# A change to a kernel

A Trainium2 kernel in raw Bass. Each change is traced through the code before it is run; then its result is given, and at the end why.

## The inputs

From the reference program:

~~~python
kernel_name = 'mk_adj_resnorm_d1_adj_r2_e5d22d'
_drawn_inputs = setup_inputs
def setup_inputs(seed: int=0):
    np.random.seed(seed)
    _w = jnp.asarray
    def _rec_inputs():
        import jax
        import jax.numpy as jnp
        _gk = jax.random.key(seed)
        x = 0.0002141 + 1 * jax.random.normal(jax.random.fold_in(_gk, 1), (128, 64, 384), jnp.float32)
        _a = jax.random.bernoulli(jax.random.fold_in(_gk, 2), 0.125, (128, 64, 64))
        _a = jnp.logical_or(_a, jnp.swapaxes(_a, -1, -2))
        _a = jnp.logical_or(_a, jnp.eye(64, dtype=bool))
        adj = _a.astype(jnp.int32)
        return (x, adj)
    x, adj = _rec_inputs()
    def _L0_gnn_setup():
        import jax, jax.numpy as jnp
        import numpy as np
        B, S, HID, DEP, DS, NTYPES = (8, 128, 384, 64, 384, 45)
        NEG = -1000000000.0
        key = jax.random.key(seed)
        ks = jax.random.split(key, 10)
        sc = lambda fan_in: 1.0 / np.sqrt(fan_in)
        return {'h': jax.random.normal(ks[0], (B, S, HID), dtype=jnp.float32), 'dep_type_matrix': jax.random.randint(ks[1], (B, S, S), 0, NTYPES), 'dep_emb_table': jax.random.normal(ks[2], (NTYPES, DEP), dtype=jnp.float32), 'W1_w': jax.random.normal(ks[3], (HID + DEP, DS), dtype=jnp.float32) * sc(HID + DEP), 'W1_b': jnp.zeros((DS,), dtype=jnp.float32), 'W2_w': jax.random.normal(ks[4], (HID + DEP, DS), dtype=jnp.float32) * sc(HID + DEP), 'W2_b': jnp.zeros((DS,), dtype=jnp.float32), 'gcn_w': jax.random.normal(ks[5], (HID, HID), dtype=jnp.float32) * sc(HID), 'gcn_b': jnp.zeros((HID,), dtype=jnp.float32), 'Wo_w': jax.random.normal(ks[6], (DS, HID), dtype=jnp.float32) * sc(DS), 'Wo_b': jnp.zeros((HID,), dtype=jnp.float32)}
    _L0_gnn_all = _L0_gnn_setup()
    _L0_gnn_in = {k: v for k, v in _L0_gnn_all.items() if k in ('dep_emb_table', 'W1_w', 'W1_b', 'W2_w', 'W2_b', 'gcn_w', 'gcn_b', 'Wo_w', 'Wo_b')}
    del _L0_gnn_all
    return {'x': x, 'adj': adj, 'L0_gnn_dep_emb_table': _L0_gnn_in['dep_emb_table'], 'L0_gnn_W1_w': _L0_gnn_in['W1_w'], 'L0_gnn_W1_b': _L0_gnn_in['W1_b'], 'L0_gnn_W2_w': _L0_gnn_in['W2_w'], 'L0_gnn_W2_b': _L0_gnn_in['W2_b'], 'L0_gnn_gcn_w': _L0_gnn_in['gcn_w'], 'L0_gnn_gcn_b': _L0_gnn_in['gcn_b'], 'L0_gnn_Wo_w': _L0_gnn_in['Wo_w'], 'L0_gnn_Wo_b': _L0_gnn_in['Wo_b']}
def setup_inputs(seed=0):
    import zlib
    import numpy as np
    out = dict(_drawn_inputs(seed))
    spreads = {'L0_gnn_W1_b': (0.0, 0.1),
     'L0_gnn_W2_b': (0.0, 0.1),
     'L0_gnn_gcn_b': (0.0, 0.1),
     'L0_gnn_Wo_b': (0.0, 0.1)}
    factors = {}
    for name, (base, spread) in spreads.items():
        noise = np.random.default_rng([zlib.crc32(name.encode()), seed]).standard_normal(out[name].shape)
        drawn = base * np.exp(spread * noise) if base else spread * noise
        out[name] = jnp.asarray(drawn.astype(out[name].dtype))
    for name, factor in factors.items():
        out[name] = (out[name] * factor).astype(out[name].dtype)
    return out
~~~

## The kernel

This version passes the check below. Parts that the changes do not touch are left out, as marked.

~~~python
from contextlib import ExitStack
import concourse.bass as bass
from concourse import mybir
F32 = mybir.dt.float32
F32R = mybir.dt.float32r
I32 = mybir.dt.int32
ALU = mybir.AluOpType
ACT = mybir.ActivationFunctionType
AX_X = mybir.AxisListType.X
AX_XY = mybir.AxisListType.XY
P = 128
SQUARE = 32
NEG = 1.0e9
EPS = 1e-5
WARM_UP = 384, 384, 192
SHARE = 256
def gnn_layernorm_kernel(nc, x, x_t, adj, adj_t, edge, biases, w1_t, w2_t, gcn_w, wo_w, wo_b, out):
    HID, TOKENS = x_t.shape
    NODES = adj.shape[2]
    EDIM, NTYPES = edge.shape[0], edge.shape[1] - 2 * HID
    C = HID // P
    PAIRS = 4
    GT = PAIRS * P
    GROUPS = TOKENS // GT
    HALVES = PAIRS // 2
    MIX = PAIRS * NODES
    LAST = GROUPS - 1
    assert 2 * NODES == P and GROUPS % 2 == 0 and GROUPS >= 4
    x_rows = x.rearrange("b n d -> (b n) d").rearrange("(g q p) d -> g p q d", q=PAIRS, p=P)
    out_rows = out.rearrange("b n d -> (b n) d").rearrange("(g q p) d -> g p q d", q=PAIRS, p=P)
    xt_cols = x_t.rearrange("(c p) (g t) -> g p c t", p=P, t=GT)
    adj_rows = adj.rearrange("(g n e) i j -> g e i n j", e=2, n=PAIRS)
    x_pair = x.rearrange("b n d -> (b n) d").rearrange("(m p) d -> m p d", p=P)
# ... lines 34 to 37 left out
    with ExitStack() as ctx:
        def sb(name, shape, dt=F32):
            return ctx.enter_context(nc.sbuf_tensor(name, shape, dt))
        def sem(name):
            return ctx.enter_context(nc.semaphore(name))
        xt_hi = sb("xt_hi", [P, 2, C, GT], F32R)
        xt_lo = sb("xt_lo", [P, 2, C, GT], F32R)
        wo_hi = sb("wo_hi", [P, C, HID], F32R)
        wo_lo = sb("wo_lo", [P, C, HID], F32R)
        z_hi = sb("z_hi", [P, C, GT], F32R)
        z_lo = sb("z_lo", [P, C, GT], F32R)
        sb("gap0", [P, 48])
        m_hi = sb("m_hi", [P, C, HID], F32R)
        m_lo = sb("m_lo", [P, C, HID], F32R)
        hs_hi = sb("hs_hi", [P, C, GT], F32R)
        hs_lo = sb("hs_lo", [P, C, GT], F32R)
        gcn_hi = sb("gcn_hi", [P, C, HID], F32R)
        gcn_lo = sb("gcn_lo", [P, C, HID], F32R)
# ... lines 56 to 72 left out
        k_sb = sb("k_sb", [P, 1])
        xt_sb = sb("xt_sb", [P, 2, C, GT])
        x_sb = sb("x_sb", [P, 2, PAIRS, HID])
        adj_sb = sb("adj_sb", [P, 2, PAIRS, NODES], I32)
        neg_sb = sb("neg_sb", [P, 2, PAIRS, NODES])
        gt_sb = sb("gt_sb", [P, C, GT])
        less_sb = sb("less_sb", [P, C, GT])
        u_row = sb("u_row", [P, HID])
        xu_row = sb("xu_row", [P, PAIRS])
# ... lines 82 to 111 left out
        u_all = sb("u_all", [P, C, NTYPES])
        r_all = sb("r_all", [P, C, NTYPES])
        k_all = sb("k_all", [P, NTYPES])
        xu_sb = sb("xu_sb", [P, NTYPES])
        xr_sb = sb("xr_sb", [P, NTYPES])
        onehot = sb("onehot", [P, NODES, NTYPES])
        pick_u = sb("pick_u", [P, NODES])
        pick_r = sb("pick_r", [P, P])
        edges = sb("edges", [P, NODES])
        u_sb = sb("u_sb", [P, C])
        u_hi = sb("u_hi", [P, HID], F32R)
        u_lo = sb("u_lo", [P, HID], F32R)
        products = onehot[:].rearrange("p m t -> p (m t)")[:, 0:PAIRS * HID].rearrange("p (q d) -> p q d", d=HID)
        banks = ctx.enter_context(nc.psum_tensor("banks", [P, 8, 512], F32))
        bank = [banks[:, i, :] for i in range(8)]
        score = bank[0]
        SCORE0_BANK = bank[0], bank[7]
        GEMM_BANK = [bank[2], bank[3], bank[1]]
        PROJ_BANK = bank[4:7]
        PROJ1_BANK = bank[1:4]
        M_BANK = bank[4:7]
        U_BANK = bank[7]
        C_BANK = bank[3]
        C_WIDTH = 32
        WARM_BANK = bank[3]
        MIX_BANK = ((4, 4, 6), (5, 5, 7))
        BLOCKS = 0, 2, 1
        K_AT = C * NODES
        edge_loaded = [sem(f"edge_loaded{i}") for i in range(2)]
        emb_ready = sem("emb_ready")
        pair_zero = sem("pair_zero")
        bias_loaded = sem("bias_loaded")
        w12_loaded = [sem(f"w12_loaded{c}") for c in range(C)]
        gcn_loaded = sem("gcn_loaded")
        wob_loaded = sem("wob_loaded")
        wo_loaded = sem("wo_loaded")
        xt0_loaded = sem("xt0_loaded")
        xt_loaded = [sem(f"xt_loaded{i}") for i in range(2)]
        x_loaded = [sem(f"x_loaded{i}") for i in range(2)]
        y_loaded = [sem(f"y_loaded{i}") for i in range(2)]
        y_last_loaded = sem("y_last_loaded")
        adj_loaded = [sem(f"adj_loaded{i}") for i in range(2)]
        stored = [sem(f"stored{i}") for i in range(2)]
        max_zero = sem("max_zero")
        adjmax = sem("adjmax")
        rowmax_ready = sem("rowmax_ready")
        rowmax_mm = sem("rowmax_mm")
        allmax_ready = sem("allmax_ready")
        general_ready = sem("general_ready")
        ident_zero = sem("ident_zero")
        ident_ready = sem("ident_ready")
        warm_zero = sem("warm_zero")
        zero_column = sem("zero_column")
        attn_zero = sem("attn_zero")
        ones_ready = sem("ones_ready")
        c_mm = sem("c_mm")
        ngb_ready = sem("ngb_ready")
        c12_sb_ready = sem("c12_sb_ready")
        c2_ready = sem("c2_ready")
        c1_ready = sem("c1_ready")
        xt0_hi = sem("xt0_hi")
        xt0_lo = sem("xt0_lo")
        m_mm = sem("m_mm")
        m_hi_ready = sem("m_hi_ready")
        m_lo_ready = sem("m_lo_ready")
        rk_mm = sem("rk_mm")
        rk_ready = sem("rk_ready")
        gcn_hi_ready = sem("gcn_hi_ready")
        gcn_lo_ready = sem("gcn_lo_ready")
        u_mm = sem("u_mm")
        u_ready = sem("u_ready")
        u_sb_ready = sem("u_sb_ready")
        u_hi_ready = sem("u_hi_ready")
        u_diag_ready = sem("u_diag_ready")
        wo_hi_ready = sem("wo_hi_ready")
        wo_lo_ready = sem("wo_lo_ready")
        xhi = sem("xhi")
        xlo = sem("xlo")
        negm = sem("negm")
        xb = sem("xb")
        proj_mm = sem("proj_mm")
        gt_ready = sem("gt_ready")
        score_mm = sem("score_mm")
        gemm_mm = sem("gemm_mm")
        mix_part = sem("mix_part")
        xu_ready = sem("xu_ready")
        srow_ready = sem("srow_ready")
        score_half = sem("score_half")
        masked_half = sem("masked_half")
        masked = sem("masked")
        expd = sem("expd")
        normed = sem("normed")
        turned = sem("turned")
        at_ready = sem("at_ready")
        mix_begun = sem("mix_begun")
        mix_mm = sem("mix_mm")
        zhi = sem("zhi")
        zlo = sem("zlo")
        hshi = sem("hshi")
        less_ready = sem("less_ready")
        hslo = sem("hslo")
        out_mm = sem("out_mm")
        added = sem("added")
        statd = sem("statd")
        aggrd = sem("aggrd")
        veps_ready = sem("veps_ready")
        rstd_ready = sem("rstd_ready")
        y_ready = sem("y_ready")
        nmr_ready = sem("nmr_ready")
        y_end = sem("y_end")
        veps_end = sem("veps_end")
        nmean_ready = sem("nmean_ready")
        centred = sem("centred")
        tail_ready = sem("tail_ready")
        kinds_ready = sem("kinds_ready")
        zero_ready = sem("zero_ready")
        c_all_mm = sem("c_all_mm")
        c_all_ready = sem("c_all_ready")
        c12_ready = sem("c12_ready")
        tables_mm = sem("tables_mm")
        tables_ready = sem("tables_ready")
        pair_xt_loaded = sem("pair_xt_loaded")
        pair_x_loaded = sem("pair_x_loaded")
# ... lines 235 to 254 left out
        def is_general(eng):
            eng.wait_ge(general_ready, 1)
            return eng.value_load(general[0:1, 0:1], min_val=0, max_val=1) > 0
        def f32(ap):
            return ap.bitcast(F32)
        def out_bank(g, q):
            if static(g, LAST - 2) and HALVES <= q:
                return bank[(3, 2)[q - HALVES]]
            if static(g, LAST - 1):
                return bank[(3, 1, 6, 7)[q]]
            if static(g, LAST):
                return bank[(3, 1, 2, 4)[q]]
            return bank[(1, 2, 3, 1)[q]]
        def gemm_bank(g):
            return [bank[2], bank[4], bank[5]] if static(g, LAST) else GEMM_BANK
        def column(g, q):
            return q + PAIRS * max(g - (LAST - 2), 0) if isinstance(g, int) else q
        def y_home(g, slot):
            if static(g, LAST):
                return xt_sb[:, 0].rearrange("p c t -> p (c t)").rearrange("p (q d) -> p q d", d=HID)
            return y_sb[:, slot]
        def hs_home(g):
            return (xt_hi[:, 0], xt_lo[:, 0]) if static(g, LAST - 1) else (hs_hi, hs_lo)
        def mixed(f):
            at, b0, b1 = MIX * (f % 2), MIX_BANK[0][f], MIX_BANK[1][f]
            halves = banks[:, b0:b1 + 1, at:at + MIX]
            return halves.rearrange("p h (q n) -> p h q n", n=NODES)
        def by_graph(row):
            return row.rearrange("p (q h n) -> p h q n", h=2, n=NODES)
        def run(eng, body):
            body(0, 0)
            body(1, 1)
            with eng.Fori(0, (GROUPS - 4) // 2) as i:
                body(2 * i + 2, 0)
                body(2 * i + 3, 1)
            body(LAST - 1, 0)
            body(LAST, 1)
        def static(g, n):
            return isinstance(g, int) and g == n
        def before(g, n):
            return not isinstance(g, int) or g < n
        def half(g, slot):
            return g // 2 if isinstance(g, int) else (g - slot) // 2
        STORES = [HALVES * (GROUPS // 2), HALVES * (GROUPS // 2 - 1) + PAIRS + 1]
        block = ctx.enter_context(nc.Block())
        @block.sync
        def _(sp):
            def load_adj(g, slot):
                for e in range(2):
                    sp.dma_start(adj_sb[e * NODES:(e + 1) * NODES, slot], adj_rows[g][e]).then_inc(adj_loaded[slot], 16)
# ... lines 305 to 308 left out
            for c in range(1, C):
                sp.dma_start(w2t_sb[:, c, 0:HID], w2_t[c * P:(c + 1) * P]).then_inc(w12_loaded[c], 16)
            sp.dma_start(xt_sb[:, 0, :, 0:GT // 2], xt_cols[0][:, :, 0:GT // 2]).then_inc(xt0_loaded, 16)
            sp.dma_start(xt_sb[:, 0, :, GT // 2:GT], xt_cols[0][:, :, GT // 2:GT]).then_inc(xt_loaded[0], 16)
            sp.dma_start(xt_sb[:, 1], xt_cols[1]).then_inc(xt_loaded[1], 16)
            sp.dma_start(x_sb[:, 0], x_rows[0]).then_inc(x_loaded[0], 16)
            load_adj(0, 0)
# ... lines 316 to 322 left out
            def body(g, par):
# ... lines 324 to 326 left out
                if before(g, GROUPS - 2):
                    sp.wait_ge(score_mm, g + 1)
                    sp.wait_ge(xlo, g + 1)
                    sp.dma_start(xt_sb[:, par], xt_cols[g + 2]).then_inc(xt_loaded[par], 16)
                    sp.wait_ge(masked, 3 * (g + 1))
                    sp.wait_ge(adjmax, g + 1)
# ... lines 333 to 361 left out
            with sp.If(again):
                sp.sem_inc(pair_stored, 1)
                with sp.Fori(0, TOKENS // P) as n:
                    sp.wait_ge(pair_stored, 1 + 16 * n)
                    sp.dma_start(xt_sb[:, 0, :, 0:P], xt_pair[n]).then_inc(pair_xt_loaded, 16)
                    sp.dma_start(x_sb[:, 0, 0, :], x_pair[n]).then_inc(pair_x_loaded, 16)
                    sp.dma_start(adj_sb[:, 0, 0, :], adj_pair[n]).then_inc(pair_adj_loaded, 16)
# ... lines 369 to 373 left out
        def _(pe):
            def three(acc, a_hi, a_lo, b_hi, b_lo, first, last):
                pe.matmul(acc, a_hi, b_hi, start=first, stop=False)
                pe.matmul(acc, a_hi, b_lo, start=False, stop=False)
                return pe.matmul(acc, a_lo, b_hi, start=False, stop=last)
            def proj(g, par, into=PROJ_BANK, parts=range(C * C)):
                for part in parts:
                    f, c = part // C, part % C
                    fs = slice(f * P, (f + 1) * P)
                    mm = three(into[f][:, 0:GT], m_hi[:, c, fs], m_lo[:, c, fs],
                               xt_hi[:, par, c, :], xt_lo[:, par, c, :], c == 0, c == C - 1)
                    if c == C - 1:
                        mm.then_inc(proj_mm, 1)
            def score_stage(g, par):
                pe.wait_ge(gt_ready, C * (g + 1))
                for n in range(PAIRS):
# ... lines 390 to 395 left out
                    for c in range(C):
                        for e in range(2):
                            ts = slice(n * P + e * NODES, n * P + (e + 1) * NODES)
                            mm = pe.matmul(into[e * NODES:(e + 1) * NODES, n * NODES:(n + 1) * NODES],
                                           gt_sb[:, c, ts], xt_sb[:, par, c, ts], start=(c == 0), stop=(c == C - 1))
                mm.then_inc(score_mm, 1)
            def gemm(g):
                for f in range(C):
# ... lines 404 to 408 left out
                    for n, c in enumerate(BLOCKS):
                        if f == 0:
                            pe.wait_ge(zlo, C * g + n + 1)
                        mm = three(gemm_bank(g)[f][:, 0:GT], gcn_hi[:, c, fs], gcn_lo[:, c, fs],
                                   z_hi[:, c, :], z_lo[:, c, :], n == 0, n == C - 1)
                    mm.then_inc(gemm_mm, 1)
# ... lines 415 to 421 left out
                def pass_of(*streams):
                    for q in range(PAIRS):
                        for f, h in streams:
                            at = MIX * (f % 2)
                            rows = slice(h * NODES, (h + 1) * NODES)
                            for e in range(2):
                                mm = pe.matmul(
                                    bank[MIX_BANK[h][f]][e * NODES:(e + 1) * NODES, at + q * NODES:at + (q + 1) * NODES],
                                    x_sb[rows, par, q, f * P + e * NODES:f * P + (e + 1) * NODES],
                                    at_sb[rows, q * NODES:(q + 1) * NODES], start=True, stop=True)
                    return mm
# ... lines 433 to 450 left out
            def warm(n):
                pe.matmul(WARM_BANK[:, 0:n], zero[:].to_broadcast([P, P]), zero[:].to_broadcast([P, n]),
                          start=True, stop=True)
# ... lines 454 to 456 left out
            def m_stage(c, blocks=range(C)):
                pe.wait_ge(w12_loaded[c], 32)
                for d in blocks:
                    mm = pe.matmul(M_BANK[d][:, 0:HID + 1], w1t_sb[:, c, d * P:(d + 1) * P], w2t_sb[:, c, :],
                                   start=(c == 0), stop=(c == C - 1))
                    if c == C - 1:
                        mm.then_inc(m_mm, 1)
            def r_stage(d):
                for c in range(C):
                    for e in range(2):
                        at = d * P + e * NODES
                        pe.matmul(score[e * NODES:(e + 1) * NODES, d * NODES:(d + 1) * NODES],
                                  w2t_sb[:, c, at:at + NODES], c1_sb[:, c:c + 1].to_broadcast([P, NODES]),
                                  start=(c == 0), stop=(c == C - 1))
# ... lines 471 to 538 left out
            with pe.If(is_general(pe)):
# ... lines 540 to 556 left out
                mm.then_inc(tables_mm, 1)
                pe.wait_ge(tables_ready, 1)
                with pe.Fori(0, TOKENS // P) as n:
                    pe.wait_ge(pair_xt_loaded, 16 * (n + 1))
                    for f in range(C):
                        for c in range(C):
                            for part in (m_hi, m_lo):
                                pe.matmul(bank[1][:, f * P:(f + 1) * P], f32(part[:, c, f * P:(f + 1) * P]),
                                          xt_sb[:, 0, c, 0:P], start=(c == 0 and part is m_hi),
                                          stop=(c == C - 1 and part is m_lo))
                    for acc, table in ((bank[2][:, 0:HID], gcn_sb), (bank[3][:, 0:NTYPES], u_all),
                                       (bank[4][:, 0:NTYPES], r_all)):
                        for c in range(C):
                            mm = pe.matmul(acc, xt_sb[:, 0, c, 0:P], table[:, c, :],
                                           start=(c == 0), stop=(c == C - 1))
                    mm.then_inc(pair_x_mm, 1)
                    pe.wait_ge(pair_x_ready, n + 1)
                    for c in range(C):
                        pe.matmul(score[:, 0:P], gt_sb[:, c, 0:P], xt_sb[:, 0, c, 0:P], start=(c == 0), stop=False)
                    pe.wait_ge(pair_pick, 6 * n + 3)
                    pe.matmul(score[:, 0:P], pick_r[:], ident[:], start=False, stop=True).then_inc(pair_score_mm, 1)
                    pe.wait_ge(pair_attn, n + 1)
                    pe.transpose(score[:, P:2 * P], attn[:, 0, :], ident[:]).then_inc(pair_turn_mm, 1)
                    pe.wait_ge(pair_at_ready, n + 1)
                    for f in range(C):
                        mm = pe.matmul(bank[5][:, f * P:(f + 1) * P], x_sb[:, 1, 0, f * P:(f + 1) * P],
                                       at_sb[:, 0:P], start=True, stop=True)
                    mm.then_inc(pair_mix_mm, 1)
                    pe.wait_ge(pair_hs_ready, n + 1)
                    for c in range(C):
                        mm = pe.matmul(bank[6][:, 0:HID], hs_sb[:, c, 0:P], wo_sb[:, c, :],
                                       start=(c == 0), stop=(c == C - 1))
                    mm.then_inc(pair_out_mm, 1)
        @block.scalar
        def _(act):
            act.dma_start(w1t_sb[:, 0], w1_t[0:P]).then_inc(w12_loaded[0], 16)
            act.dma_start(edge_sb[0:EDIM], edge[:, 0:NTYPES + HID]).then_inc(edge_loaded[0], 16)
            act.dma_start(bias_sb[:], biases).then_inc(bias_loaded, 16)
            for c in range(1, C):
                act.dma_start(w1t_sb[:, c], w1_t[c * P:(c + 1) * P]).then_inc(w12_loaded[c], 16)
            def split_x(g, slot):
                act.wait_ge(xt_loaded[slot], 16 * (half(g, slot) + 1))
                act.copy(xt_hi[:, slot], xt_sb[:, slot]).then_inc(xhi, 1)
            def project_out(g, of=PROJ_BANK, parts=range(C)):
                for f in parts:
                    act.wait_ge(proj_mm, C * g + f + 1)
                    act.activation(gt_sb[:, f, :], of[f][:, 0:GT], ACT.Identity,
                                   bias=r_sb[:, f:f + 1]).then_inc(gt_ready, 1)
            def row_terms(g):
                act.wait_ge(xu_ready, g + 1)
                act.activation(srow[:], xu_row[:], ACT.Identity, bias=k_sb[:, 0:1]).then_inc(srow_ready, 1)
            def normalise_last(g, slot, n, pairs):
                act.wait_ge(nmr_ready, n)
                for q in pairs:
                    at = column(g, q)
                    a = act.activation(y_home(g, slot)[:, q, :], y_home(g, slot)[:, q, :], ACT.Identity,
                                       bias=nmr[:, at:at + 1], scale=rstd[:, at:at + 1])
                a.then_inc(y_end, 1)
            act.wait_ge(xt0_loaded, 16)
            for c in range(C):
                act.copy(xt_hi[:, 0, c, 0:GT // 2], xt_sb[:, 0, c, 0:GT // 2]).then_inc(xt0_hi, 1)
            act.wait_ge(xt_loaded[0], 16)
            act.copy(xt_hi[:, 0, :, GT // 2:GT], xt_sb[:, 0, :, GT // 2:GT]).then_inc(xhi, 1)
            for d in range(C):
                act.wait_ge(m_mm, d + 1)
                act.copy(m_hi[:, d, :], M_BANK[d][:, 0:HID]).then_inc(m_hi_ready, 1)
            split_x(1, 1)
            act.wait_ge(gcn_loaded, 16)
            act.copy(gcn_hi[:], gcn_sb[:]).then_inc(gcn_hi_ready, 1)
            act.wait_ge(rk_ready, 2)
            project_out(0)
            row_terms(0)
            act.wait_ge(wo_loaded, 16)
            act.copy(wo_hi[:], wo_sb[:]).then_inc(wo_hi_ready, 1)
            def weigh(g):
                if static(g, 0):
                    act.wait_ge(masked_half, 3)
                else:
                    act.wait_ge(masked, 3 * (g + 1))
                for q in range(PAIRS):
                    if static(g, 0) and q == HALVES:
                        act.wait_ge(masked, 3)
                    a = act.activation(prob[:, q, :], rel[:, q, :], ACT.Exp, bias=nmax[:, q:q + 1],
                                       accum_out=psum_row[:, q:q + 1])
                a.then_inc(expd, 1)
            def split_z(g):
                act.wait_ge(mix_part, g + 1)
                for n, f in enumerate(BLOCKS):
                    if n == 1:
                        act.wait_ge(mix_mm, g + 1)
                    elif n == C - 1:
                        act.wait_ge(zlo, C * g + 1)
                    act.copy(by_graph(z_hi[:, f, :]), mixed(f)).then_inc(zhi, 1)
            def hidden(g):
                if static(g, 0):
                    act.wait_ge(ngb_ready, 1)
                else:
                    act.wait_ge(hslo, C * g)
                for f in range(C):
                    act.wait_ge(gemm_mm, C * g + f + 1)
                    act.activation(hs_home(g)[0][:, f, :], gemm_bank(g)[f][:, 0:GT], ACT.Relu,
                                   bias=gb_sb[:, f:f + 1]).then_inc(hshi, 1)
                    act.wait_ge(hshi, C * g + f + 1)
                    act.activation(less_sb[:, f, :], f32(hs_home(g)[0][:, f, :]), ACT.Identity,
                                   bias=ngb_sb[:, f:f + 1]).then_inc(less_ready, 1)
            def body(g, par):
                if static(g, 0):
                    weigh(g)
                    project_out(1, PROJ1_BANK)
                    return
                split_z(g - 1)
                if static(g, 1):
                    row_terms(g)
                    split_x(g + 1, 1 - par)
                weigh(g)
                hidden(g - 1)
                if before(g, LAST - 1):
                    split_x(g + 2, par)
                if before(g, LAST):
                    project_out(g + 1)
                    row_terms(g + 1)
                else:
                    split_z(g)
                    normalise_last(LAST - 2, 1, 1, (0, 1))
# ... lines 681 to 695 left out
            with act.If(is_general(act)):
                with act.Fori(0, TOKENS // P) as n:
# ... lines 698 to 700 left out
                    act.wait_ge(pair_turn_mm, n + 1)
                    act.copy(at_sb[:, 0:P], score[:, P:2 * P]).then_inc(pair_at_ready, 1)
                    act.wait_ge(pair_mix_mm, n + 1)
                    for f in range(C):
                        a = act.activation(hs_sb[:, f, 0:P], bank[5][:, f * P:(f + 1) * P], ACT.Relu,
                                           bias=gb_sb[:, f:f + 1])
                    a.then_inc(pair_hs_ready, 1)
        @block.vector
        def _(dve):
            def row_products(g, slot):
                dve.wait_ge(x_loaded[slot], 16 * (half(g, slot) + 1))
                if not static(g, 0):
                    dve.wait_ge(srow_ready, g)
                for q in range(PAIRS):
                    a = dve.scalar_tensor_tensor(products[:, q, :], x_sb[:, slot, q, :], 1.0, u_row[:], ALU.mult, ALU.mult,
                                                 accum_out=xu_row[:, q:q + 1])
                a.then_inc(xu_ready, 1)
            def add_x(g, slot, q):
                if q == 0:
                    dve.wait_ge(xb, g + 1)
                dve.wait_ge(out_mm, PAIRS * g + q + 1)
                dve.tensor_tensor(y_home(g, slot)[:, q, :], out_bank(g, q)[:, 0:HID], y_home(g, slot)[:, q, :],
                                  ALU.add).then_inc(added, 1)
            def statistics(g, slot, q):
                dve.wait_ge(added, PAIRS * g + q + 1)
                dve.bn_stats(stats[:, q, :], y_home(g, slot)[:, q, :]).then_inc(statd, 1)
            def residual(g, slot, q):
                add_x(g, slot, q)
                statistics(g, slot, q)
            def moments(g, pairs):
                for q in pairs:
                    a = dve.bn_aggr(mv[:, column(g, q), :], stats[:, q, :])
                a.then_inc(aggrd, 1)
            def normalise(g, slot, n, pairs):
                dve.wait_ge(rstd_ready, n)
                for q in pairs:
                    at = column(g, q)
                    a = dve.tensor_scalar(y_home(g, slot)[:, q, :], y_home(g, slot)[:, q, :], mv[:, at, 0:1], rstd[:, at:at + 1],
                                          ALU.subtract, ALU.mult)
                a.then_inc(y_ready, 1)
            dve.memset(zero[:], 0.0).then_inc(warm_zero, 1)
            dve.memset(w2t_sb[:, 0, HID:HID + 1], 0.0).then_inc(zero_column, 1)
            dve.memset(attn[:], 0.0).then_inc(attn_zero, 1)
            dve.memset(ones[:], 1.0).then_inc(ones_ready, 1)
            dve.wait_ge(ones_ready, 1)
            dve.memset(adj_max[:], 0).then_inc(max_zero, 1)
            dve.memset(edge_pair[:], 0.0).then_inc(pair_zero, 1)
            dve.wait_ge(pair_zero, 1)
            dve.wait_ge(edge_loaded[0], 16)
            dve.tensor_copy(edge_pair[0:EDIM, 0:1], emb1_sb[:, 1:2])
            dve.tensor_copy(edge_pair[EDIM:2 * EDIM, 1:2], emb1_sb[:, 1:2]).then_inc(emb_ready, 1)
            dve.tensor_copy(emb2_sb, emb1_sb)
            dve.wait_ge(bias_loaded, 16)
            dve.tensor_scalar(ngb_sb[:], gb_sb, -1.0, None, ALU.mult).then_inc(ngb_ready, 1)
            dve.wait_ge(c_mm, 1)
            dve.tensor_tensor(w2t_sb[:, 1:C, HID], C_BANK[:, 3 * C_WIDTH:2 * C * C_WIDTH:2 * C_WIDTH], b2_sb[:, 1:C],
                              ALU.add).then_inc(c2_ready, 1)
            dve.tensor_tensor(c2_sb[:], C_BANK[:, C_WIDTH:2 * C * C_WIDTH:2 * C_WIDTH], b2_sb, ALU.add).then_inc(c2_ready, 1)
            dve.tensor_tensor(c1_sb[:], C_BANK[:, 0:2 * C * C_WIDTH:2 * C_WIDTH], b1_sb, ALU.add).then_inc(c1_ready, 1)
            dve.wait_ge(c2_ready, 2)
            dve.wait_ge(c1_ready, 1)
            dve.tensor_tensor(c12_sb[:], c1_sb[:], c2_sb[:], ALU.mult).then_inc(c12_sb_ready, 1)
            for c in range(C):
                dve.wait_ge(xt0_hi, c + 1)
                dve.tensor_tensor(xt_lo[:, 0, c, 0:GT // 2], xt_sb[:, 0, c, 0:GT // 2],
                                  f32(xt_hi[:, 0, c, 0:GT // 2]), ALU.subtract).then_inc(xt0_lo, 1)
            for d in range(C):
                dve.wait_ge(m_hi_ready, d + 1)
                dve.tensor_tensor(m_lo[:, d, :], M_BANK[d][:, 0:HID], f32(m_hi[:, d, :]),
                                  ALU.subtract).then_inc(m_lo_ready, 1)
            dve.tensor_copy(u_sb[:], banks[:, 4:7, HID]).then_inc(u_sb_ready, 1)
            dve.wait_ge(ident_ready, 1)
            dve.wait_ge(u_sb_ready, 1)
            dve.tensor_copy(ones_r[:], ones[:])
            for d in range(C):
                a = dve.tensor_scalar(u_hi[:, d * P:(d + 1) * P], ident[:], u_sb[:, d:d + 1], None, ALU.mult)
            a.then_inc(u_hi_ready, 1)
            dve.wait_ge(u_hi_ready, 1)
            for d in range(C):
                a = dve.scalar_tensor_tensor(u_lo[:, d * P:(d + 1) * P], ident[:], u_sb[:, d:d + 1],
                                             f32(u_hi[:, d * P:(d + 1) * P]), ALU.mult, ALU.subtract)
            a.then_inc(u_diag_ready, 1)
            dve.wait_ge(rk_mm, 1)
            dve.tensor_copy(r_sb[:], score[:, 0:K_AT:NODES]).then_inc(rk_ready, 1)
            dve.tensor_reduce(k_sb[:], score[:, K_AT:K_AT + C], AX_X, ALU.add).then_inc(rk_ready, 1)
            dve.wait_ge(u_mm, 1)
            dve.tensor_copy(u_row[:], U_BANK[:, 0:HID]).then_inc(u_ready, 1)
            dve.wait_ge(u_ready, 1)
            row_products(0, 0)
            dve.wait_ge(gcn_hi_ready, 1)
            dve.tensor_tensor(gcn_lo[:], gcn_sb[:], f32(gcn_hi[:]), ALU.subtract).then_inc(gcn_lo_ready, 1)
            def most(slot):
                dve.tensor_tensor(adj_max[:], adj_max[:], adj_sb[:, slot], ALU.max).then_inc(adjmax, 1)
            def low_z(g):
                for n, f in enumerate(BLOCKS):
                    dve.wait_ge(zhi, C * g + n + 1)
                    for h in range(HALVES):
                        a = dve.tensor_tensor(by_graph(z_lo[:, f, :])[:, h], mixed(f)[:, h],
                                              by_graph(f32(z_hi[:, f, :]))[:, h], ALU.subtract)
                    a.then_inc(zlo, 1)
            def low_hidden(g, f):
                dve.wait_ge(less_ready, C * g + f + 1)
                dve.scalar_tensor_tensor(hs_home(g)[1][:, f, :], gemm_bank(g)[f][:, 0:GT], ngb_sb[:, f:f + 1],
                                         less_sb[:, f, :], ALU.max, ALU.subtract).then_inc(hslo, 1)
            def turn(g):
                dve.wait_ge(normed, 2 * (g + 1))
                dve.transpose(at_sb[:], weights[:].rearrange("p q n -> p (q n)")).then_inc(turned, 1)
                if static(g, LAST):
                    low_hidden(g - 1, 0)
                dve.wait_ge(turned, g + 1)
                crossed = at_sb[:].rearrange("p (q n) -> p q n", n=NODES)
                for to, of in ((1, 0), (0, 1), (3, 2), (2, 3)):
                    i, j = of % 2 * SQUARE, to % 2 * SQUARE
                    a = dve.transpose(crossed[to * SQUARE:(to + 1) * SQUARE, :, i:i + SQUARE],
                                      weights[of * SQUARE:(of + 1) * SQUARE, :, j:j + SQUARE])
                a.then_inc(at_ready, 1)
            def mask_scores(pairs, into, slot, done, count):
                qs = slice(pairs.start, pairs.stop)
                for q in pairs:
                    a = dve.scalar_tensor_tensor(rel[:, q, :], into[:, q * NODES:(q + 1) * NODES],
                                                 srow[:, q:q + 1], adj_sb[:, slot, q, :], ALU.add, ALU.mult)
                a.then_inc(done, 1)
                dve.wait_ge(done, count + 1)
                dve.tensor_tensor(rel[:, qs], rel[:, qs], neg_sb[:, slot, qs], ALU.add).then_inc(done, 1)
                dve.wait_ge(done, count + 2)
                dve.tensor_reduce(nmax[:, qs], rel[:, qs], AX_X, ALU.max, negate=True).then_inc(done, 1)
            def body(g, par):
                if not static(g, 0):
# ... lines 829 to 920 left out
                def spread(row):
                    return row.rearrange("p (o t) -> p o t", o=1).to_broadcast([P, NODES, NTYPES])
# ... lines 923 to 926 left out
                    dve.tensor_copy(x_sb[:, 1, 0, :], bank[2][:, 0:HID])
                    dve.tensor_copy(xr_sb[:], bank[4][:, 0:NTYPES])
                    dve.tensor_tensor(xu_sb[:], bank[3][:, 0:NTYPES], k_all[:], ALU.add).then_inc(pair_x_ready, 1)
                    dve.wait_ge(pair_adj_loaded, 32 * (n + 1))
                    for side, row in ((1, xr_sb), (0, xu_sb)):
                        done = 6 * n + (0 if side else 3)
                        if not side:
                            dve.wait_ge(pair_pick, done)
                        dve.tensor_tensor(onehot[:], adj_sb[:, side, 0, :].rearrange("p (m o) -> p m o", o=1)
                                          .to_broadcast([P, NODES, NTYPES]), spread(kinds[:]),
                                          ALU.is_equal).then_inc(pair_pick, 1)
                        dve.wait_ge(pair_x_ready, n + 1)
                        dve.wait_ge(pair_pick, done + 1)
                        dve.tensor_tensor(onehot[:], onehot[:], spread(row[:]), ALU.mult).then_inc(pair_pick, 1)
                        dve.wait_ge(pair_pick, done + 2)
                        if side:
                            for h in range(2):
                                ps = slice(h * NODES, (h + 1) * NODES)
                                a = dve.tensor_reduce(pick_r[ps, ps], onehot[ps], AX_X, ALU.add)
                        else:
                            a = dve.tensor_reduce(pick_u[:], onehot[:], AX_X, ALU.add)
                        a.then_inc(pair_pick, 1)
                    dve.wait_ge(pair_score_mm, n + 1)
                    dve.wait_ge(pair_pick, 6 * (n + 1))
                    for h in range(2):
                        ps = slice(h * NODES, (h + 1) * NODES)
                        a = dve.tensor_tensor(rel[ps, 0, :], score[ps, ps], pick_u[ps], ALU.add)
                    a.then_inc(pair_rel, 1)
                    dve.tensor_scalar(edges[:], adj_sb[:, 0, 0, :], 0, None, ALU.not_equal).then_inc(pair_rel, 1)
                    dve.wait_ge(pair_rel, 5 * n + 2)
                    dve.tensor_scalar(neg_sb[:, 0, 0, :], edges[:], NEG, -NEG, ALU.mult, ALU.add)
                    dve.tensor_tensor(rel[:, 0, :], rel[:, 0, :], edges[:], ALU.mult).then_inc(pair_rel, 1)
                    dve.wait_ge(pair_rel, 5 * n + 3)
                    dve.tensor_tensor(rel[:, 0, :], rel[:, 0, :], neg_sb[:, 0, 0, :], ALU.add).then_inc(pair_rel, 1)
                    dve.wait_ge(pair_rel, 5 * n + 4)
                    dve.tensor_reduce(nmax[:, 0:1], rel[:, 0, :], AX_X, ALU.max, negate=True).then_inc(pair_rel, 1)
                    dve.wait_ge(pair_exp, n + 1)
                    dve.reciprocal(rsum[:, 0:1], psum_row[:, 0:1]).then_inc(pair_rsum, 1)
                    dve.wait_ge(pair_rsum, n + 1)
                    for h in range(2):
                        ps = slice(h * NODES, (h + 1) * NODES)
                        a = dve.tensor_tensor(attn[ps, 0, ps], prob[ps, 0, :],
                                              rsum[ps, 0:1].to_broadcast([NODES, NODES]), ALU.mult)
                    a.then_inc(pair_attn, 1)
                    dve.wait_ge(pair_out_mm, n + 1)
                    dve.wait_ge(pair_x_loaded, 16 * (n + 1))
                    dve.tensor_tensor(y_sb[:, 0, 0, :], bank[6][:, 0:HID], x_sb[:, 0, 0, :],
                                      ALU.add).then_inc(pair_y, 1)
                    dve.wait_ge(pair_y, 3 * n + 1)
                    dve.tensor_tensor(y_sb[:, 0, 0, :], y_sb[:, 0, 0, :], wob_sb[:], ALU.add).then_inc(pair_y, 1)
                    dve.wait_ge(pair_y, 3 * n + 2)
                    dve.bn_stats(stats[:, 0, :], y_sb[:, 0, 0, :]).then_inc(pair_y, 1)
                    dve.wait_ge(pair_y, 3 * (n + 1))
                    dve.tensor_copy(stats[:, 1, :], stats[:, 0, :])
                    dve.bn_aggr(mv[:, 0, :], stats[:, 0, :]).then_inc(pair_aggr, 1)
                    dve.wait_ge(pair_rstd, n + 1)
                    dve.tensor_scalar(y_sb[:, 0, 0, :], y_sb[:, 0, 0, :], mv[:, 0, 0:1], rstd[:, 0:1],
                                      ALU.subtract, ALU.mult).then_inc(pair_y_ready, 1)
        @block.gpsimd
        def _(pool):
            def split_x(g, slot):
                pool.wait_ge(xhi, g + 1)
                pool.tensor_tensor(xt_lo[:, slot], xt_sb[:, slot], f32(xt_hi[:, slot]),
                                   ALU.subtract).then_inc(xlo, 1)
            def mask(g, slot):
                pool.tensor_scalar(neg_sb[:, slot], adj_sb[:, slot], NEG, -NEG, ALU.mult, ALU.add).then_inc(negm, 1)
            def bias_x(g, slot):
                if static(g, LAST):
                    pool.wait_ge(y_last_loaded, 16)
                else:
                    pool.wait_ge(y_loaded[slot], 16 * (half(g, slot) + 1))
                pool.tensor_tensor(y_home(g, slot), y_home(g, slot),
                                   wob_sb[:].rearrange("p (o n) -> p o n", o=1).to_broadcast([P, PAIRS, HID]),
                                   ALU.add).then_inc(xb, 1)
            def inverse_std(n, g, qs):
                qs = slice(column(g, qs.start), column(g, qs.start) + qs.stop - qs.start)
                pool.wait_ge(aggrd, n)
                pool.tensor_tensor(veps[:, qs], mv[:, qs, 1], eps_sb[:, qs], ALU.add).then_inc(veps_ready, 1)
                pool.wait_ge(veps_ready, n)
                pool.tensor_tensor(rstd[:, qs], veps[:, qs], mhalf[:, qs], ALU.pow).then_inc(rstd_ready, 1)
            def shift(n, g, pairs):
                pool.wait_ge(rstd_ready, n)
                for q in pairs:
                    at = column(g, q)
                    a = pool.tensor_scalar(nmr[:, at:at + 1], mv[:, at, 0:1], rstd[:, at:at + 1], -1.0, ALU.mult, ALU.mult)
                a.then_inc(nmr_ready, 1)
            pool.memset(mhalf[:], -0.5)
            pool.memset(eps_sb[:], EPS)
            pool.iota(kinds[:], pattern=[[1, NTYPES]], base=0, channel_multiplier=0).then_inc(kinds_ready, 1)
            pool.memset(ident[:], 0.0).then_inc(ident_zero, 1)
            pool.wait_ge(ident_zero, 1)
            pool.affine_select(out=ident[:], in_=ident[:], compare_op=ALU.not_equal, fill=1.0, base=0,
                               pattern=[[-1, P]], channel_multiplier=1).then_inc(ident_ready, 1)
            pool.wait_ge(xhi, 1)
            pool.tensor_tensor(xt_lo[:, 0, :, GT // 2:GT], xt_sb[:, 0, :, GT // 2:GT],
                               f32(xt_hi[:, 0, :, GT // 2:GT]), ALU.subtract).then_inc(xlo, 1)
            split_x(1, 1)
            pool.wait_ge(adj_loaded[0], 32)
            mask(0, 0)
            pool.wait_ge(wob_loaded, 16)
            def body(g, par):
                if not (static(g, 0) or static(g, 1) or static(g, LAST)):
                    inverse_std(g - 1, g - 2, slice(0, PAIRS))
                pool.wait_ge(normed, 2 * (g + 1))
                if before(g, LAST):
                    pool.wait_ge(adj_loaded[1 - par], 32 * (half(g + 1, 1 - par) + 1))
                if static(g, 1):
                    pool.wait_ge(wo_hi_ready, 1)
                    pool.tensor_tensor(wo_lo[:], wo_sb[:], f32(wo_hi[:]), ALU.subtract).then_inc(wo_lo_ready, 1)
                    pool.wait_ge(xu_ready, g + 2)
                elif not (static(g, 0) or static(g, LAST)):
                    pool.wait_ge(y_ready, HALVES * (g - 1))
                if not static(g, 0):
                    bias_x(g - 1, 1 - par)
                if static(g, LAST):
                    bias_x(g, par)
                    inverse_std(g - 1, g - 2, slice(0, PAIRS))
                    shift(g - 1, g - 2, range(PAIRS))
                    for h in range(HALVES):
                        inverse_std(g + h, g - 1, slice(2 * h, 2 * h + 2))
                        shift(g + h, g - 1, (2 * h, 2 * h + 1))
                    return
                mask(g + 1, 1 - par)
                if before(g, LAST - 1):
                    split_x(g + 2, par)
            run(pool, body)
            for q in range(PAIRS - 1):
                inverse_std(LAST + 2 + q, LAST, slice(q, q + 1))
                shift(LAST + 2 + q, LAST, (q,))
            end = slice(column(LAST, PAIRS - 1), column(LAST, PAIRS - 1) + 1)
            pool.wait_ge(veps_end, 1)
            pool.tensor_tensor(rstd[:, end], veps[:, end], mhalf[:, end], ALU.pow).then_inc(rstd_ready, 1)
            with pool.If(is_general(pool)):
                with pool.Fori(0, TOKENS // P) as n:
                    pool.wait_ge(pair_aggr, n + 1)
                    pool.tensor_tensor(veps[:, 0:1], mv[:, 0, 1:2], eps_sb[:, 0:1], ALU.add).then_inc(pair_veps, 1)
                    pool.wait_ge(pair_veps, n + 1)
                    pool.tensor_tensor(rstd[:, 0:1], veps[:, 0:1], mhalf[:, 0:1], ALU.pow).then_inc(pair_rstd, 1)
def kernel(x, adj, L0_gnn_dep_emb_table, L0_gnn_W1_w, L0_gnn_W1_b, L0_gnn_W2_w, L0_gnn_W2_b,
           L0_gnn_gcn_w, L0_gnn_gcn_b, L0_gnn_Wo_w, L0_gnn_Wo_b):
    import numpy as np
    import concourse.bacc as bacc
    from concourse.bass_utils import run_bass_kernel_spmd
    x = np.asarray(x)
    hid = x.shape[2]
    w1, w2 = np.asarray(L0_gnn_W1_w), np.asarray(L0_gnn_W2_w)
    def columns(b):
        return np.asarray(b).reshape(-1, P).T
    laid_out = {
        "x": x,
        "x_t": x.reshape(-1, hid).T,
        "adj": np.asarray(adj),
        "adj_t": np.asarray(adj).transpose(0, 2, 1),
        "edge": np.concatenate([np.asarray(L0_gnn_dep_emb_table).T, w1[hid:], w2[hid:]], axis=1),
        "biases": np.concatenate([columns(b) for b in (L0_gnn_W1_b, L0_gnn_W2_b, L0_gnn_gcn_b)], axis=1),
# ... lines 1082 to 1089 left out
    for name, a in laid_out.items():
        a = np.ascontiguousarray(a)
        arrays[f"in_{name}_dram"] = a
        args.append(nc.dram_tensor(f"in_{name}_dram", a.shape, mybir.dt.from_np(a.dtype), kind="ExternalInput").ap())
    out = nc.dram_tensor("out_0_dram", x.shape, F32, kind="ExternalOutput").ap()
# ... lines 1095 to 1098 left out
~~~

## The check

Each version is built for the chip and then run in the instruction-level simulator with its race detector on. The run must end, and the outputs must be finite and agree with the reference within bounds. A version can fail by a data race, a semaphore race, a deadlock, NaN or inf, wrong values, a read of memory that it has not written, or a refusal by the build. The simulator fills memory that was never written with NaN and refuses most reads of bytes that still belong to an earlier tile.

## Change 1, to the kernel above

~~~diff
--- before.py
+++ after.py
@@ -170,6 +170,7 @@
         c2_ready = sem("c2_ready")
         c1_ready = sem("c1_ready")
         xt0_hi = sem("xt0_hi")
+        xt0_half = sem("xt0_half")
         xt0_lo = sem("xt0_lo")
         m_mm = sem("m_mm")
         m_hi_ready = sem("m_hi_ready")
@@ -615,8 +616,6 @@
             act.wait_ge(xt0_loaded, 16)
             for c in range(C):
                 act.copy(xt_hi[:, 0, c, 0:GT // 2], xt_sb[:, 0, c, 0:GT // 2]).then_inc(xt0_hi, 1)
-            act.wait_ge(xt_loaded[0], 16)
-            act.copy(xt_hi[:, 0, :, GT // 2:GT], xt_sb[:, 0, :, GT // 2:GT]).then_inc(xhi, 1)
             for d in range(C):
                 act.wait_ge(m_mm, d + 1)
                 act.copy(m_hi[:, d, :], M_BANK[d][:, 0:HID]).then_inc(m_hi_ready, 1)
@@ -764,6 +763,8 @@
                 dve.wait_ge(xt0_hi, c + 1)
                 dve.tensor_tensor(xt_lo[:, 0, c, 0:GT // 2], xt_sb[:, 0, c, 0:GT // 2],
                                   f32(xt_hi[:, 0, c, 0:GT // 2]), ALU.subtract).then_inc(xt0_lo, 1)
+            dve.wait_ge(xt_loaded[0], 16)
+            dve.tensor_copy(xt_hi[:, 0, :, GT // 2:GT], xt_sb[:, 0, :, GT // 2:GT]).then_inc(xt0_half, 1)
             for d in range(C):
                 dve.wait_ge(m_hi_ready, d + 1)
                 dve.tensor_tensor(m_lo[:, d, :], M_BANK[d][:, 0:HID], f32(m_hi[:, d, :]),
@@ -985,7 +986,7 @@
         @block.gpsimd
         def _(pool):
             def split_x(g, slot):
-                pool.wait_ge(xhi, g + 1)
+                pool.wait_ge(xhi, g)
                 pool.tensor_tensor(xt_lo[:, slot], xt_sb[:, slot], f32(xt_hi[:, slot]),
                                    ALU.subtract).then_inc(xlo, 1)
             def mask(g, slot):
@@ -1017,7 +1018,7 @@
             pool.wait_ge(ident_zero, 1)
             pool.affine_select(out=ident[:], in_=ident[:], compare_op=ALU.not_equal, fill=1.0, base=0,
                                pattern=[[-1, P]], channel_multiplier=1).then_inc(ident_ready, 1)
-            pool.wait_ge(xhi, 1)
+            pool.wait_ge(xt0_half, 1)
             pool.tensor_tensor(xt_lo[:, 0, :, GT // 2:GT], xt_sb[:, 0, :, GT // 2:GT],
                                f32(xt_hi[:, 0, :, GT // 2:GT]), ALU.subtract).then_inc(xlo, 1)
             split_x(1, 1)
~~~

### Trace

1. The hunks, in order.
   - A semaphore `xt0_half` is added.
   - ScalarE loses `act.wait_ge(xt_loaded[0], 16)` and the copy of the second half of `xt_hi[:, 0]` that incremented `xhi`.
   - VectorE gains that wait and a `tensor_copy` of the same half, which increments `xt0_half`.
   - GpSimd `split_x` waits `xhi >= g` in place of `g + 1`.
   - The GpSimd wait before the second half of `xt_lo[:, 0]` becomes `xt0_half >= 1`.

2. Count of `xhi`. Before, the half copy gave 1, `split_x(1, 1)` gave 2, and `split_x(g, slot)` gave g + 1. Now ScalarE `split_x(1, 1)` gives 1, `split_x(2, 0)` in body 1 gives 2, and group g gives g. GpSimd `split_x(1, 1)` waits `xhi >= 1`, `split_x(2, 0)` waits 2, and the last, g = LAST, waits LAST. The totals match. In the loop, body(g) with `split_x(g + 2, par)` waits g + 2, again the matching count.

3. Which ScalarE calls raise `xhi`? Body 1 has `split_x(g + 1, 1 - par)`, group 2. Each body with `before(g, LAST - 1)` has `split_x(g + 2, par)`: body 1 gives group 3, body 2 gives group 4, and body LAST - 2 gives LAST. Body 0 returns early. The order is 1, 2, 3, ..., LAST, so no group is skipped.

4. Do other printed lines wait on `xhi`? The sync queue waits `xlo`, not `xhi`. TensorE waits for the splits lie in omitted lines (around 433 to 538), and the diff does not touch them. If one of them waited on `xhi` with the old count, it would now stand one short; the printed lines show none. `xlo` is raised only after the GpSimd subtraction has waited for the high half, so a TensorE wait on `xlo` covers both halves.

5. Count of `xlo`: the half subtraction gives 1 and `split_x(1, 1)` gives 2, both unchanged. The sync wait `xlo >= g + 1` still covers group g, including the read of `xt_sb[:, 0]`.

6. Does the reload of `xt_sb[:, 0]` with group 2 stay ordered behind the new VectorE read? The DMA waits `score_mm >= 1` and `xlo >= 1`. `xlo` reaches 1 after the GpSimd half subtraction, which waited `xt0_half`, raised on completion of the VectorE copy. Closed. The first-half VectorE subtraction is unchanged; TensorE must consume its result before scoring.

7. Later writer of the half: ScalarE `split_x(2, 0)` overwrites `xt_hi[:, 0]`. It waits `xt_loaded[0] >= 32`, met only after that DMA, which follows `xlo >= 1`, hence after `xt0_half`. Ordered against the VectorE write. `xt0_loaded` is a separate semaphore, so `xt_loaded[0] >= 16` has only the second-half load as its first increment; group 2's load cannot start before `xlo`.

8. Does VectorE deadlock at the added wait? `xt_loaded[0]` comes from a sync DMA issued in the prologue, without dependence on VectorE in the printed lines. The copy precedes the `m_lo` loop, which waits `m_hi_ready`; ScalarE reaches `m_hi` with one wait less. GpSimd waits `xt0_half` after issuing the `affine_select` that raises `ident_ready`, so the wait does not hold that increment back; VectorE's wait on `ident_ready` comes later. No cycle.

9. Did the removed ScalarE wait cover anything else? ScalarE's `split_x(1, 1)` waits `xt_loaded[1]`, and half(1, 1) = 0 gives 16. The `m_hi` copies wait `m_mm`. `project_out(0)` waits `proj_mm`. None reads the second half of `xt_sb[:, 0]`. Closed.

10. Is the rounding the same? The destination is F32R, the source F32, as in the ScalarE copy. VectorE writes other F32R tiles, for instance `xt_lo` and `m_lo` by `tensor_tensor`, `u_hi` by `tensor_scalar`, and `ones_r[:]` by `tensor_copy`. That last one is exactly an F32 to F32R copy on VectorE, which closes the operand question. The low part is computed from the high half actually written, so a different rounding is compensated.

11. Operands: `xt_hi[:, 0, :, 256:512]` is [128, 3, 256] on both sides, SBUF, same partitions, one input. The first-half writes lie in columns 0 to 255, disjoint. VectorE's neighbours: the preceding subtractions read the first half of `xt_hi`, and the following `m_lo` writes another tile. No hazard on the same engine. Port contention with GpSimd only delays.

12. GpSimd `split_x(1, 1)` now waits `xhi >= 1`, raised only by the whole-tile copy of group 1. Semaphore waits meet a single increment order from one engine, so no semaphore race.

13. Forecast: a pass. The riskiest access is GpSimd's read of the second half of `xt_hi[:, 0]`, closed by `pool.wait_ge(xt0_half, 1)`. The remaining doubt is an omitted TensorE wait on `xhi` or an ordering relied on through it.

Verdict before the run: it passes the check (chance of passing: 84 in 100).

### Result

The version passed the check. It also gave the right result on a Trainium2 chip.

## Why change 1 passed

A near version failed with a semaphore race:

~~~text
SemaphoreRace: Activation (I-1590) increments semaphore 156:xhi from 1 to 2 and is not ordered after Pool (I-2627)'s wait for it >= 1, which can be met by DVE (I-1941) (incremented it to 1) and also by this update: on hardware the wait may pass after either.
~~~

From that version to this one:

~~~diff
--- before.py
+++ after.py
@@ -171,4 +171,5 @@
         c1_ready = sem("c1_ready")
         xt0_hi = sem("xt0_hi")
+        xt0_half = sem("xt0_half")
         xt0_lo = sem("xt0_lo")
         m_mm = sem("m_mm")
@@ -764,5 +765,5 @@
                                   f32(xt_hi[:, 0, c, 0:GT // 2]), ALU.subtract).then_inc(xt0_lo, 1)
             dve.wait_ge(xt_loaded[0], 16)
-            dve.tensor_copy(xt_hi[:, 0, :, GT // 2:GT], xt_sb[:, 0, :, GT // 2:GT]).then_inc(xhi, 1)
+            dve.tensor_copy(xt_hi[:, 0, :, GT // 2:GT], xt_sb[:, 0, :, GT // 2:GT]).then_inc(xt0_half, 1)
             for d in range(C):
                 dve.wait_ge(m_hi_ready, d + 1)
@@ -986,5 +987,5 @@
         def _(pool):
             def split_x(g, slot):
-                pool.wait_ge(xhi, g + 1)
+                pool.wait_ge(xhi, g)
                 pool.tensor_tensor(xt_lo[:, slot], xt_sb[:, slot], f32(xt_hi[:, slot]),
                                    ALU.subtract).then_inc(xlo, 1)
@@ -1018,5 +1019,5 @@
             pool.affine_select(out=ident[:], in_=ident[:], compare_op=ALU.not_equal, fill=1.0, base=0,
                                pattern=[[-1, P]], channel_multiplier=1).then_inc(ident_ready, 1)
-            pool.wait_ge(xhi, 1)
+            pool.wait_ge(xt0_half, 1)
             pool.tensor_tensor(xt_lo[:, 0, :, GT // 2:GT], xt_sb[:, 0, :, GT // 2:GT],
                                f32(xt_hi[:, 0, :, GT // 2:GT]), ALU.subtract).then_inc(xlo, 1)
~~~

The fragile place is the count on `xhi`. The second-half copy of `xt_hi[:, 0]` moved from ScalarE to VectorE, and ScalarE's `split_x(1, 1)` no longer follows it on one queue.

In the near version both engines raised `xhi`: VectorE's half copy to 1, ScalarE's update from 1 to 2. Pool's wait for `xhi >= 1` could then be met by either, and nothing ordered ScalarE's increment after that wait or after VectorE's increment. ScalarE's `split_x(1, 1)` waits only `xt_loaded[1]`, so it could come first, and Pool would read a half not yet written. The message names this: Activation's increment against Pool's wait, met by DVE "and also by this update".

The passing version gives the VectorE copy its own semaphore, `.then_inc(xt0_half, 1)`, and Pool waits `pool.wait_ge(xt0_half, 1)`. In the printed lines `xhi` then has ScalarE as its only incrementer, with group g bringing it to g, which `pool.wait_ge(xhi, g)` matches. The original kernel was protected because ScalarE made both increments in queue order.

The rule behind the message is that a wait must not be satisfiable by an increment from elsewhere that is ordered neither after the wait nor after the increments that the wait counted.

The trace in hindsight. The forecast was right. Steps 2, 3 and 12 decided it: ScalarE raises `xhi` once per group from 1 on, and Pool's waits match; the half copy has its own `xt0_half`. Step 12 names a single incrementing engine, which is exactly what the near version lacked, though the trace never spelled out the race that sharing `xhi` would make.

Step 4 left TensorE's waits, in left-out lines, open, and step 6 assumed there that TensorE consumes the first-half result before scoring. The pass shows that no such line broke this version in the simulator, and the chip run gave the right result; it does not show what those lines say.

To carry over. When one of several increments of a semaphore moves to another engine, check whether a wait can now be met by either engine's increment, with the one it does not count ordered neither after the wait nor after the increments it counts; if so, give the moved producer its own semaphore and recount every remaining wait.
